# A change to a kernel

A Trainium2 kernel in raw Bass. Each change is traced through the code before it is run; then its result is given, and at the end why.

## The inputs

From the reference program:

~~~python
kernel_name = 'mk_seq_postln_d1_jaxref_r4_90f761'
_drawn_inputs = setup_inputs
def setup_inputs(seed: int=0):
    np.random.seed(seed)
    _w = jnp.asarray
    def _L0_attn_setup():
        import jax, jax.numpy as jnp
        import numpy as np
        NUM_HEADS = 16
        ATT_WINDOW = 128
        GLOBAL_SIZE = 64
        key = jax.random.key(seed)
        ks = jax.random.split(key, 10)
        B, S, HID = (1, 512, 256)
        w = lambda k: jax.random.normal(k, (HID, HID), jnp.float32) * 0.02
        b = lambda k: jax.random.normal(k, (HID,), jnp.float32) * 0.02
        return {'x': jax.random.normal(ks[0], (B, S, HID), jnp.float32), 'wq': w(ks[1]), 'bq': b(ks[2]), 'wk': w(ks[3]), 'bk': b(ks[4]), 'wv': w(ks[5]), 'bv': b(ks[6]), 'wo': w(ks[7]), 'bo': b(ks[8])}
    _L0_attn_in = _L0_attn_setup()
    def _L0_ffn_setup():
        import jax, jax.numpy as jnp
        import numpy as np
        B, T, D, E, H = (8, 512, 256, 8, 64)
        LN_EPS = 1e-05
        key = jax.random.key(seed)
        ks = jax.random.split(key, 4)
        return {'x': jax.random.normal(ks[0], (B, T, D), dtype=jnp.float32), 'Wg': jax.random.normal(ks[1], (E, D), dtype=jnp.float32) * 0.02, 'ln_scale': jnp.ones((E, D), dtype=jnp.float32), 'ln_bias': jnp.zeros((E, D), dtype=jnp.float32), 'W1': jax.random.normal(ks[2], (E, D, H), dtype=jnp.float32) * 0.02, 'b1': jnp.zeros((E, H), dtype=jnp.float32), 'W2': jax.random.normal(ks[3], (E, H, D), dtype=jnp.float32) * 0.02, 'b2': jnp.zeros((E, D), dtype=jnp.float32)}
    _L0_ffn_in = _L0_ffn_setup()
    _d = {'L0_attn_x': _L0_attn_in['x'], 'L0_attn_wq': _L0_attn_in['wq'], 'L0_attn_bq': _L0_attn_in['bq'], 'L0_attn_wk': _L0_attn_in['wk'], 'L0_attn_bk': _L0_attn_in['bk'], 'L0_attn_wv': _L0_attn_in['wv'], 'L0_attn_bv': _L0_attn_in['bv'], 'L0_attn_wo': _L0_attn_in['wo'], 'L0_attn_bo': _L0_attn_in['bo'], 'L0_ffn_Wg': _L0_ffn_in['Wg'], 'L0_ffn_ln_scale': _L0_ffn_in['ln_scale'], 'L0_ffn_ln_bias': _L0_ffn_in['ln_bias'], 'L0_ffn_W1': _L0_ffn_in['W1'], 'L0_ffn_b1': _L0_ffn_in['b1'], 'L0_ffn_W2': _L0_ffn_in['W2'], 'L0_ffn_b2': _L0_ffn_in['b2']}
    _x0 = _d['L0_attn_x']
    _d['L0_attn_x'] = jax.random.normal(jax.random.fold_in(jax.random.key(seed), 1), (2, 2048, 256), dtype=_x0.dtype)
    del _x0
    return _d
def setup_inputs(seed=0):
    import zlib
    import numpy as np
    out = dict(_drawn_inputs(seed))
    spreads = {'L0_ffn_ln_scale': (1.0, 0.6),
     'L0_ffn_ln_bias': (0.0, 2.0),
     'L0_ffn_b1': (0.0, 0.8),
     'L0_ffn_b2': (0.0, 0.1)}
    factors = {'L0_attn_wq': 8.0,
     'L0_attn_bq': 8.0,
     'L0_attn_wk': 8.0,
     'L0_attn_bk': 40.745,
     'L0_attn_wv': 8.0,
     'L0_attn_bv': 4.929,
     'L0_attn_wo': 5.678,
     'L0_attn_bo': 5.328}
    for name, (base, spread) in spreads.items():
        noise = np.random.default_rng([zlib.crc32(name.encode()), seed]).standard_normal(out[name].shape)
        drawn = base * np.exp(spread * noise) if base else spread * noise
        out[name] = jnp.asarray(drawn.astype(out[name].dtype))
    for name, factor in factors.items():
        out[name] = (out[name] * factor).astype(out[name].dtype)
    return out
~~~

## The kernel

This version passes the check below. Parts that the changes do not touch are left out, as marked.

~~~python
import concourse.bass as bass
from concourse import mybir
from contextlib import ExitStack
def windowed_attention_then_top1_experts(
    nc: bass.Bass,
    x_dram: bass.AP,
    wq_dram: bass.AP,
    bq_dram: bass.AP,
    wk_dram: bass.AP,
    bk_dram: bass.AP,
    wv_dram: bass.AP,
    bv_dram: bass.AP,
# ... lines 13 to 22 left out
):
# ... lines 24 to 30 left out
    P = 128
    B, S, HID = x_dram.shape
# ... lines 33 to 38 left out
    NW = B * S // WINDOW
    WPB = S // WINDOW
    KC = HID // P
# ... lines 42 to 50 left out
    EXPERTS, _, EH = w1_dram.shape
# ... lines 52 to 63 left out
    with ctx:
        def sb(name, shape, dt=fp32):
            return ctx.enter_context(nc.sbuf_tensor(name, shape, dt))
        def sem(name):
            return ctx.enter_context(nc.semaphore(name))
        SLOTS = 4
        ROUNDS = NW // (2 * QUADS)
        ohT = sb("ohT", [P, 2, GT], bf16)
        with ExitStack() as first:
            def early_sb(name, shape, dt=fp32):
                return first.enter_context(nc.sbuf_tensor(name, shape, dt))
            w_raw = early_sb("w_raw", [P, 4, KC, HID])
            dg = early_sb("dg", [P, UNITS, HPU * P])
            probs = early_sb("probs", [P, UNITS, HPU * P])
            xg = early_sb("xg", [P, HID])
            xgT = early_sb("xgT", [P, KC, P])
            cid = early_sb("cid", [P, P], i32)
            cbits = early_sb("cbits", [P, P], i32)
            cvals = early_sb("cvals", [P, P])
            colbits = early_sb("colbits", [P, 2, 2 * NW], i32)
            colvals = early_sb("colvals", [P, 2, 2 * NW])
        w1_part = [sb(f"w1_part{i}", [P, KC, EXPERTS * EH], fp32r) for i in range(2)]
# ... lines 86 to 93 stand in the diff
        ident = sb("ident", [P, P])
        ident_b = sb("ident_b", [P, P], bf16)
        pid = sb("pid", [P, 1], i32)
        pbits = sb("pbits", [P, 9], i32)
        pvals = sb("pvals", [P, 9])
        is_glob = sb("is_glob", [P, 1])
        tokens = sb("tokens", [P, 2 * NW])
        rest_mask = sb("rest_mask", [P, 2, 2 * NW])
        row_of = sb("row_of", [P, 3])
        q_scale = sb("q_scale", [P, 2, P])
        global_keys = sb("global_keys", [P, P])
        lift_row = sb("lift_row", [P, HPU + 2])
        lift = sb("lift", [P, HPU, P], fp32r)
        zeros16 = sb("zeros16", [P, HEADS])
# ... lines 108 to 115 left out
        with ExitStack() as attention_only:
            xs = attention_only.enter_context(nc.sbuf_tensor("xs", [P, 2, HID], fp32))
            xT = attention_only.enter_context(nc.sbuf_tensor("xT", [P, 2, KC, P], fp32))
# ... lines 119 to 183 left out
        ps = ctx.enter_context(nc.psum_tensor("ps", [P, 8, 512], fp32))
        ps_all = ps[:, 0:UNITS, :].rearrange("p u (j k) -> p (u j) k", k=P)
        ps_xq = ps[:, 4, :]
        ps_kv = ps[:, 5, :]
# ... lines 188 to 204 left out
            if not isinstance(count, int) or count > 0:
                eng.wait_ge(s, count)
        def upto(n):
            return min(n, NW) if isinstance(n, int) else n
        ld_xg, ld_bo, ld_gate, ld_w1, ld_w2, ld_b = (
            sem(n) for n in ("ld_xg", "ld_bo", "ld_gate", "ld_w1", "ld_w2", "ld_b"))
        ld_w = [sem(f"ld_proj{i}") for i in range(4)]
        ld_x = [sem(f"ld_x{i}") for i in range(ROUNDS)]
        pool_const = sem("pool_const")
        dve_const = sem("dve_const")
        va_zero = sem("va_zero")
        late_const = sem("late_const")
        consts_ready = sem("consts_ready")
        table_zero = sem("table_zero")
# ... lines 219 to 226 stand in the diff
        xgT_ready = sem("xgT_ready")
        qg_in_psum = sem("qg_in_psum")
        kg_in_psum = sem("kg_in_psum")
        vg_in_psum = sem("vg_in_psum")
        qgf_ready, qg_high_ready, qg_ready = (sem(n) for n in ("qgf_ready", "qg_high_ready", "qg_ready"))
        kg_high_ready, kg_ready = (sem(n) for n in ("kg_high_ready", "kg_ready"))
        vg_ready = sem("vg_ready")
        bias_in_psum = sem("bias_in_psum")
        out_bias_ready = sem("out_bias_ready")
        b1_in_psum = sem("b1_in_psum")
        w1_ready = sem("w1_ready")
        gs_in_psum = sem("gs_in_psum")
        gs_scaled = sem("gs_scaled")
        gs_max = sem("gs_max")
# ... lines 241 to 250 left out
        rest_stored = sem("rest_stored")
        guards_in_table = sem("guards_in_table")
        rest_in_table = [sem(f"rest_in_table{i}") for i in range(ROUNDS)]
        first_sums_in_table = sem("first_sums_in_table")
        other_sums_in_table = sem("other_sums_in_table")
        xsum_in_psum = sem("xsum_in_psum")
        xsum_ready = sem("xsum_ready")
        x_rest_in_psum = sem("x_rest_in_psum")
        x_rest_ready = sem("x_rest_ready")
        v_rest_in_psum = sem("v_rest_in_psum")
        v_rest_ready = sem("v_rest_ready")
        g_rest_in_psum = sem("g_rest_in_psum")
        g_rest_scaled = sem("g_rest_scaled")
        b2_ready = sem("b2_ready")
        ffn_w_ready = sem("ffn_w_ready")
# ... lines 266 to 273 stand in the diff
        q_ready = sem("q_ready")
        k_in_psum = sem("k_in_psum")
        v_in_psum = sem("v_in_psum")
        k_high_ready = sem("k_high_ready")
        k_ready = sem("k_ready")
        v_ready = sem("v_ready")
        scores_in_psum = sem("scores_in_psum")
        max_ready = sem("max_ready")
        guard_ready = sem("guard_ready")
        bound_high_ready = sem("bound_high_ready")
        bound_low_ready = sem("bound_low_ready")
        boundsT_in_psum = sem("boundsT_in_psum")
        boundsT_ready = sem("boundsT_ready")
        turned_scores_in_psum = sem("turned_scores_in_psum")
# ... lines 288 to 336 left out
        WQ, WK, WV, WO = range(4)
# ... lines 338 to 341 left out
        AHEAD = 2
# ... lines 343 to 369 left out
        def _(sp):
            sp.dma_start(xg[:], x_dram.rearrange("b (g s) d -> (b g) s d", s=STRIDE)[:, 0, :]).then_inc(ld_xg, 16)
            def load_w(i, w):
                sp.dma_start(w_raw[:, i, :, :], w.rearrange("(c p) n -> p c n", p=P)).then_inc(ld_w[i], 16)
            load_w(WQ, wq_dram)
            load_w(WK, wk_dram)
            def load_x(w, p):
                need(sp, xT_in_psum, w - 1)
                sp.dma_start(xs[:, p, :], x_w[:, bass.ds(w, 1), :]).then_inc(xs_ready[p], 16)
# ... lines 379 to 381 left out
            def rest_to_table(g):
                sp.dma_start(table[:].rearrange("p (w c) -> p w c", c=EXW)[:, g * k:(g + 1) * k, 0:NV],
                             rest_dram.rearrange("(w k) c -> k w c", k=2)[0:1, g * k:(g + 1) * k, :]
                             .broadcast_to([P, k, NV])).then_inc(rest_in_table[g], 16)
            def sums_to_table(g):
                sp.wait_ge(rest_in_table[g], 16)
                sp.dma_start(to_table[:, g * k:(g + 1) * k, 0:NV],
                             by_window[:, g * k:(g + 1) * k, 0:NV]).then_inc(other_sums_in_table if g else first_sums_in_table, 16)
            def step(t, s, steady=False):
                if live(t + 5, steady):
                    load_x(t + 5, (s + 1) % 2)
                if not steady and t == 0:
                    sp.wait_ge(v_rest_ready, 1)
                    sp.dma_start(rest_dram, v_rest[:]).then_inc(rest_stored, 16)
                    sp.wait_ge(rest_stored, 16)
                    rest_to_table(0)
                    sp.wait_ge(g_sums_ready, 1)
                    sp.dma_start(scratch[:, 0:NV], g_row[:, 0:NV]).then_inc(g_stored, 16)
                    sp.wait_ge(g_stored, 32)
                    sums_to_table(0)
                if not steady and 1 <= t < ROUNDS:
                    rest_to_table(t)
                if not steady and 1 < t <= ROUNDS - 1:
                    sums_to_table(t - 1)
                if not steady and t == ROUNDS - 1:
# ... lines 407 to 413 stand in the diff
            load_w(WO, wo_dram)
            load_x(1, 1)
            for c in range(KC):
                sp.dma_start(w1[:, c, :, :], w1_dram[:, c * P:(c + 1) * P, :].rearrange("e p h -> p e h")).then_inc(ld_w1, 16)
            sp.dma_start(out_bias[:], bo_dram.rearrange("(a n) -> a n", a=1).broadcast_to([P, HID])).then_inc(ld_bo, 16)
            for w in (2, 3):
                load_x(w, w % 2)
            sp.wait_ge(g_bound, 1)
            sp.dma_start(scratch[:, NV:EXW], g_row[:, NV:EXW]).then_inc(g_stored, 16)
            sp.wait_ge(g_stored, 16)
            sp.wait_ge(table_zero, 1)
            sp.dma_start(to_table[:, :, NV:EXW], by_window[:, :, NV:EXW]).then_inc(guards_in_table, 16)
            load_x(4, 0)
            for r in range(3):
                sp.dma_start(b2_f[EXPERTS * r:EXPERTS * (r + 1), :], b2_dram).then_inc(ld_b, 16)
            attention_steps(sp, step, first=0)
            def step(n, p, steady=False):
                out_t = out_dram.rearrange("b (w p) d -> p (b w) d", p=P)
                if not steady and n == NG + 1:
                    for j in range(2):
                        half = slice(j * TG // 2, (j + 1) * TG // 2)
                        sp.wait_ge(last_out_ready, j + 1)
                        sp.dma_start(out_t[:, (n - 2) * TG:(n - 1) * TG, :][:, half, :], yout[:, p, half, :]).then_inc(stored[p], 16)
                elif live_group(n - 2, steady):
                    sp.wait_ge(yout_ready, n - 1)
                    sp.dma_start(out_t[:, bass.ds((n - 2) * TG, TG), :], yout[:, p, :, :]).then_inc(stored[p], 16)
            expert_steps(sp, step)
            sp.wait_ge(stored[0], 16 * (NG // 2))
            sp.wait_ge(stored[1], 16 * (NG // 2 + 1))
        @block.gpsimd
        def _(pool):
            pool.memset(zeros16[:], 0.0).then_inc(pool_const, 1)
            pool.memset(ident[:], 0.0).then_inc(pool_const, 1)
            pool.iota(pid[:], pattern=[[0, 1]], base=0, channel_multiplier=1).then_inc(pool_const, 1)
            pool.iota(cid[:], pattern=[[1, P]], base=0, channel_multiplier=0).then_inc(pool_const, 1)
            pool.wait_ge(pool_const, 4)
            pool.affine_select(out=ident[:], in_=ident[:], compare_op=ALU.not_equal, fill=1.0, base=0,
                               pattern=[[-1, P]], channel_multiplier=1).then_inc(pool_const, 1)
            pool.memset(global_keys[:], 0.0).then_inc(pool_const, 1)
            pool.memset(bounds[:], 0.0).then_inc(pool_const, 1)
            pool.memset(tokens[:], 0.0).then_inc(pool_const, 1)
            pool.wait_ge(pool_const, 8)
            pool.memset(global_keys[:, 0:P:STRIDE], 1.0).then_inc(pool_const, 1)
            pool.memset(tokens[:, NW - 2:NW - 1], 1.0).then_inc(pool_const, 1)
            pool.memset(table[:].rearrange("p (w c) -> p w c", c=EXW)[:, :, NV:EXW], 0.0).then_inc(table_zero, 1)
# ... lines 459 to 467 stand in the diff
            def take_low(n, p, pair):
                half = slice(pair * 2 * P, (pair + 1) * 2 * P)
                need(pool, h_in_psum, 4 * (n - 1))
                pool.wait_ge(high_ready, 2 * n + pair + 1)
                pool.tensor_tensor(xh_part[1][:, p, :, half], xhT[:, p, :, half], xh_part[0][:, p, :, half].bitcast(fp32),
                                   ALU.subtract).then_inc(low_ready, 1)
# ... lines 474 to 481 stand in the diff
                    pool.wait_ge(first_sums_in_table, 16)
                    pool.tensor_tensor(wide(rest[:, p, :]), wide(table[:, bass.ds((t - 2) * EXW, NV)]),
                                       e_val[:, p, :].unsqueeze(2).broadcast_to([P, HEADS, VA]), ALU.mult).then_inc(rest_ready, 1)
                if cur:
                    pool.wait_ge(guard_ready, t + 1)
                    pool.wait_ge(bound_high_ready, t + 1)
                    pool.tensor_tensor(by_quad(bounds[:], HPU), guard[:, p, :].rearrange("p (u j) -> p u j", j=HPU),
                                       by_quad(bounds[:], 0), ALU.subtract).then_inc(bound_low_ready, 1)
                    need(pool, e_ready, t - 1)
                    pool.wait_ge(guards_in_table, 16)
                    pool.tensor_tensor(e_arg[:, p, :], table[:, bass.ds(t * EXW + NV, HEADS)], guard[:, p, :],
                                       ALU.subtract).then_inc(e_arg_ready, 1)
                if older:
                    pool.wait_ge(stats_ready, t - 3)
                if pp:
                    need(pool, residual_ready, t - 3)
                    need(pool, aT_in_psum, t - 3)
                    pool.wait_ge(rden_ready, t - 1)
                    pool.tensor_tensor(attn[:, p, :].rearrange("p (h e) -> p h e", e=DH),
                                       wide(num[:, p, :])[:, :, 0:DH],
                                       rden[:, p, :].unsqueeze(2).broadcast_to([P, HEADS, DH]), ALU.mult).then_inc(attn_ready, 1)
                    pool.wait_ge(out_bias_ready, 1)
                    pool.tensor_tensor(biased[:, p, :], row(rows, t - 2, HID), out_bias[:], ALU.add).then_inc(biased_ready, 1)
                if older:
                    pool.tensor_tensor(row(rows, t - 4, HID), residual[:, p, :],
                                       mean_var[:, p, 0:1].broadcast_to([P, HID]), ALU.subtract).then_inc(centred, 1)
# ... lines 508 to 521 stand in the diff
            pool.memset(ohT[:], 0.0).then_inc(late_const, 1)
            pool.memset(b2_stack[:], 0.0).then_inc(late_const, 1)
            pool.wait_ge(late_const, 4)
            pool.memset(others_off[0:EXPERTS], CUT).then_inc(late_const, 1)
            pool.affine_select(out=ident_b[:], in_=ident_b[:], compare_op=ALU.not_equal, fill=1.0, base=0,
                               pattern=[[-1, P]], channel_multiplier=1).then_inc(late_const, 1)
            off = others_off[0:EXPERTS].rearrange("r c (k h) -> r c k h", k=EPC)
            pool.wait_ge(late_const, 6)
            pool.affine_select(out=off, in_=off, compare_op=ALU.not_equal, fill=0.0, base=0,
                               pattern=[[-EPC, FC], [-1, EPC], [0, EH]], channel_multiplier=1).then_inc(late_const, 1)
            pool.iota(rank_i[:], pattern=[[-1, EXPERTS]], base=EXPERTS, channel_multiplier=0).then_inc(late_const, 1)
            attention_steps(pool, step, first=0, split=2 * SLOTS, between=lambda: pool.wait_ge(other_sums_in_table, 16 * (ROUNDS - 1)))
            pool.wait_ge(w2_high_ready, 1)
            pool.tensor_tensor(w2_part[1][:], w2[:], w2_part[0][:].bitcast(fp32), ALU.subtract).then_inc(w2_low_ready, 1)
            def step(n, p, steady=False):
                pp = live_group(n - 2, steady) and (steady or n < NG + 1)
                if pp:
                    need(pool, stored[p], 16 * ((n - 2) // 2))
                    pool.wait_ge(ystat_ready, n - 1)
                    pool.tensor_tensor(yout[:, p, :, :], ysum[:, p, :, :], ystat[:, p, :, 0:1].broadcast_to([P, TG, HID]),
                                       ALU.subtract).then_inc(y_centred, 1)
                for c in range(2):
                    if live_group(n, steady):
                        pool.wait_ge(hm_high_ready, 4 * n + c + 1)
                        pool.tensor_tensor(hm_part[1][:, p, c, :], hT[:, c, :], hm_part[0][:, p, c, :].bitcast(fp32),
                                           ALU.subtract).then_inc(hm_low_ready[0], 1)
# ... lines 548 to 556 left out
        def _(act):
            for i, src in enumerate((wg_dram, ln_scale_dram, ln_bias_dram)):
                act.dma_start(vec_rows[EXPERTS * i:EXPERTS * (i + 1), :], src).then_inc(ld_gate, 16)
            for i, src in enumerate((bq_dram, bk_dram)):
# ... lines 561 to 565 left out
            act.activation(e_val[:, 0, :], zeros16[:], ACT.Exp)
            rows_v = rows[:].rearrange("p (w d) -> p w d", d=HID)
            def load_rows(i):
                k = NW // ROUNDS
                act.dma_start(rows_v[:, i * k:(i + 1) * k, :], x_w[:, i * k:(i + 1) * k, :]).then_inc(ld_x[i], 16)
            def copy(dst, src):
                return act.activation(dst, src, ACT.Copy)
            def key_high(s, bank):
                for c in range(KC):
                    last = act.activation(k_part[0][:, s, c, :], bank[:, c * P:(c + 1) * P], ACT.Identity, bias=bk_col[:, c:c + 1])
                return last
            def query_high(s):
                return copy(q_part[0][:, s], qf[:])
            def turned_x(w, p):
# ... lines 580 to 586 stand in the diff
                key_high(s, ps_kv).then_inc(k_high_ready, 1)
            def values_of(w, s):
                act.wait_ge(v_in_psum, w + 1)
                need(act, pv_in_psum, w - 3)
                copy(padded(va[:, s, :])[:, :, 0:DH],
                     ps_kv[:, HID:2 * HID].rearrange("p (h e) -> p h e", e=DH)).then_inc(v_ready, 1)
            def queries_of(w, s):
                need(act, turned_scores_in_psum, w - 3)
                act.wait_ge(qf_ready, w + 1)
                query_high(s).then_inc(q_high_ready, 1)
            act.wait_ge(xgT_in_psum, 1)
            copy(xgT[:].rearrange("p c n -> p (c n)"), ps[:, 5, 0:HID]).then_inc(xgT_ready, 1)
            load_rows(0)
            act.wait_ge(vecT_in_psum, 1)
            copy(b1[:], ps[:, 4, KC * NVEC:KC * NVEC + FC])
            copy(vecT[:].rearrange("p c n -> p (c n)"), ps[:, 4, 0:KC * NVEC]).then_inc(vecT_ready, 1)
            act.wait_ge(kg_in_psum, 1)
            act.wait_ge(vecT_ready, 1)
            key_high(GSLOT, ps[:, 7, :]).then_inc(kg_high_ready, 1)
            turned_x(0, 0)
            load_rows(1)
# ... lines 608 to 622 stand in the diff
            act.wait_ge(vg_in_psum, 1)
            copy(padded(vg)[:, :, 0:DH], ps[:, 6, HID:2 * HID].rearrange("p (h e) -> p h e", e=DH)).then_inc(vg_ready, 1)
            values_of(0, 0)
            load_rows(3)
            turned_x(1, 1)
            keys_of(1, 1)
            queries_of(1, 1)
            values_of(1, 1)
            act.wait_ge(g_bound, 1)
            act.activation(eg[:], g_row[:, NV:EXW], ACT.Exp, scale=-1.0).then_inc(eg_ready, 1)
            def scale_rows(n, pair):
                for j in (2 * pair, 2 * pair + 1):
                    w = TG * n + j
                    act.activation(xh[:, j, :], row(rows, w, HID), ACT.Copy, scale=rs2[:, bass.ds(w, 1)]).then_inc(xh_ready, 1)
# ... lines 637 to 650 left out
            def hidden_high(n, p, c):
                need(act, y_in_psum, 4 * (n - 1))
                act.wait_ge(h_ready, 4 * n + c + 1)
                copy(hm_part[0][:, p, c, :], hT[:, c, :]).then_inc(hm_high_ready, 1)
            def keep_logits(n):
                need(act, z_in_psum, n)
                act.wait_ge(zT_in_psum, n + 1)
                copy(zT[:], group_banks(n)[2][:, 0:P]).then_inc(zT_ready, 1)
# ... lines 659 to 663 left out
            def step(t, s, steady=False):
                p = s % 2
                ahead, cur, prev, pp, old = (live(t + k, steady) for k in (AHEAD, 0, -1, -2, -3))
                if ahead:
                    turned_x(t + AHEAD, p)
                if old:
                    need(act, o_in_psum, t - 3)
                    act.wait_ge(aT_in_psum, t - 2)
                    copy(aT[:].rearrange("p c n -> p (c n)"), ps_rao[:, 0:HID]).then_inc(aT_ready, 1)
                if not steady and t == 0:
                    act.wait_ge(xsum_in_psum, 1)
                    copy(pvT[:], ps_rao).then_inc(xsum_ready, 1)
                if not steady and t == 1:
                    act.wait_ge(g_pv, 1)
                    copy(pvT[:], ps_pv).then_inc(g_pvT_ready, 1)
                if pp:
                    need(act, sums_in_psum, t - 2)
                    act.wait_ge(pv_in_psum, t - 1)
                    copy(pvT[:], ps_pv).then_inc(pvT_ready, 1)
# ... lines 683 to 686 left out
                if ahead:
                    keys_of(t + AHEAD, (s + AHEAD) % SLOTS)
# ... lines 689 to 695 left out
                if not steady and t == 0:
# ... lines 697 to 700 left out
                    copy(x_rest[:].rearrange("p c n -> p (c n)"), ps_rao[:, 0:KC * 2 * NW]).then_inc(x_rest_ready, 1)
                if cur:
                    need(act, turned_scores_in_psum, t)
                    act.wait_ge(boundsT_in_psum, t + 1)
                    copy(boundsT[:], ps_pv[:, 0:P]).then_inc(boundsT_ready, 1)
                if ahead:
                    values_of(t + AHEAD, (s + AHEAD) % SLOTS)
                    queries_of(t + AHEAD, (s + AHEAD) % SLOTS)
# ... lines 709 to 723 left out
                if not steady and t == NW + 2:
                    act.wait_ge(turned_scores_in_psum, NW)
                    act.wait_ge(ld_w2, 16)
                    copy(w2_part[0][:], w2[:]).then_inc(w2_high_ready, 1)
# ... lines 728 to 747 left out
        def _(dve):
# ... lines 749 to 782 left out
            def put_weight(i):
                dve.wait_ge(wT_in_psum, i + 1)
                for c in range(KC):
                    last = dve.tensor_copy(wT[:, i, c, :].rearrange("p (o u m) -> p o u m", o=KC, u=QUADS),
# ... lines 787 to 798 left out
            for k in range(2):
                dve.scalar_tensor_tensor(rest_mask[:, k, :], colvals[:, 0, :], row_of[:, 1:2], rest_mask[:, k, :],
                                         ALU.is_equal, ALU.subtract)
# ... lines 802 to 805 left out
            def key_low(s, bank):
                for c in range(KC):
                    last = dve.scalar_tensor_tensor(k_part[1][:, s, c, :], bank[:, c * P:(c + 1) * P], bk_col[:, c:c + 1],
                                                    k_part[0][:, s, c, :].bitcast(fp32), ALU.add, ALU.subtract)
                return last
            def queries_of(w):
                need(dve, q_ready, w)
                dve.wait_ge(q_in_psum, w + 1)
                queries(0, ps_xq[:, HID:2 * HID])
                queries(1, ps_xq[:, HID:2 * HID]).then_inc(qf_ready, 1)
            def keys_of(w, s):
                dve.wait_ge(k_high_ready, w + 1)
                key_low(s, ps_kv).then_inc(k_ready, 1)
# ... lines 819 to 825 left out
            dve.tensor_tensor(q_part[1][:, GSLOT], qf[:], q_part[0][:, GSLOT].bitcast(fp32), ALU.subtract).then_inc(qg_ready, 1)
# ... lines 827 to 849 left out
            for b in range(B):
                dve.tensor_tensor(in_batch(b, dg_all), in_batch(b, dg_all),
                                  g_row[b * GLOBALS:(b + 1) * GLOBALS, NV:EXW].unsqueeze(2).broadcast_to(per_batch),
                                  ALU.subtract).then_inc(gs_shifted, 1)
# ... lines 854 to 858 left out
            for k in range(EPC):
                part = slice(k * EH, (k + 1) * EH)
                last = dve.tensor_tensor(b1s[part, :], ps[part, 7, HID + k:HID + EPC * FC:EPC], b1[part, :], ALU.add)
            last.then_inc(ffn_w_ready, 1)
            dve.tensor_tensor(out_bias[:], ps_pv[:, 0:HID], out_bias[:], ALU.add).then_inc(out_bias_ready, 1)
            for j in range(HPU):
                dve.scalar_tensor_tensor(lift[:, j, :], global_keys[:], lift_row[:, HPU + 1:HPU + 2],
                                         lift_row[:, j:j + 1].broadcast_to([P, P]), ALU.mult, ALU.subtract)
# ... lines 867 to 878 left out
            def factors(first, end, k0, k1):
                part = slice(first, end)
                var = stats[:].rearrange("p (w s) -> p w s", s=2)[:, part, 1]
                n, r = NEWTON_STEPS, rs1[:, part]
                for k in range(k0, k1):
                    if k == 0:
                        dve.wait_ge(moments_ready, end)
                        last = dve.tensor_scalar(nx[:, part], var, EPS, None, ALU.add)
                    else:
                        dve.wait_ge(ln_step, (0 if first == 0 else FACTOR_STEPS - 1) + k)
                    if 1 <= k <= n:
                        last = newton_of(k - 1, nx[:, part], r, nt[:, part])
                    if k == n + 1:
                        last = dve.tensor_tensor(var1[:, part], r, r, ALU.mult)
                    if k == n + 2:
                        last = dve.tensor_tensor(var1[:, part], var1[:, part], var, ALU.mult)
                    if k == n + 3:
                        last = dve.tensor_scalar(var1[:, part], var1[:, part], EPS, None, ALU.add)
                    if n + 4 <= k < FACTOR_STEPS - 1:
                        last = newton_of(k - n - 4, var1[:, part], rs2[:, part], nt[:, part])
                    if k == FACTOR_STEPS - 1:
                        last = dve.tensor_tensor(rs2[:, part], r, rs2[:, part], ALU.mult)
# ... lines 901 to 926 left out
            def step(t, s, steady=False):
                p = s % 2
                ahead, cur, pp, old, older = (live(t + k, steady) for k in (AHEAD, 0, -2, -3, -4))
# ... lines 930 to 955 left out
                if ahead:
                    queries_of(t + AHEAD)
                    keys_of(t + AHEAD, (s + AHEAD) % SLOTS)
# ... lines 959 to 998 left out
                if not steady and t == NW - 1:
                    for k in range(ROUTE_STEPS):
                        route(k, 0)
                    for pair in range(2):
                        half = slice(pair * 2 * P, (pair + 1) * 2 * P)
                        dve.tensor_tensor(xh_part[1][:, 0, :, half], xhT[:, 0, :, half], xh_part[0][:, 0, :, half].bitcast(fp32),
                                          ALU.subtract).then_inc(low_ready, 1)
# ... lines 1006 to 1010 left out
            def split_first_layer(k):
# ... lines 1012 to 1019 left out
                if k == 2:
                    dve.tensor_tensor(low[:], w1s, high[:].bitcast(fp32), ALU.subtract).then_inc(w1_ready, 1)
            def stack_second_bias():
# ... lines 1023 to 1026 left out
                link(dve.tensor_tensor(b2_t[0], b2_f, b2_h[:, 0, :], ALU.subtract))
                link(dve.tensor_copy(b2_h[:, 1, :], b2_t[0]))
                link(dve.tensor_tensor(b2_t[1], b2_t[0], b2_h[:, 1, :], ALU.subtract))
# ... lines 1030 to 1037 left out
            def step(n, p, steady=False):
# ... lines 1039 to 1066 left out
                def hidden_low(m, pm, c):
                    dve.wait_ge(hm_high_ready, 4 * m + c + 1)
                    dve.tensor_tensor(hm_part[1][:, pm, c, :], hT[:, c, :], hm_part[0][:, pm, c, :].bitcast(fp32),
                                      ALU.subtract).then_inc(hm_low_ready[1], 1)
# ... lines 1071 to 1092 left out
                if not steady and n == NG + 1:
                    need(dve, stored[p], 16 * ((n - 2) // 2))
                    dve.wait_ge(yrs_ready, n - 1)
                    for j in range(TG):
                        last = dve.tensor_scalar(yout[:, p, j, :], ysum[:, p, j, :], ystat[:, p, j, 0:1], yrs[:, p, j:j + 1],
                                                 ALU.subtract, ALU.mult)
# ... lines 1099 to 1106 left out
        def _(pe):
            mm = nc.tensor.matmul
            def product(out, lhsT, rhs):
                for c in range(KC):
                    last = mm(out, lhsT(c), rhs(c), start=(c == 0), stop=(c == KC - 1))
                return last
            pe.wait_ge(pool_const, 5)
            pe.wait_ge(ld_xg, 16)
            for c in range(KC):
                last = nc.tensor.transpose(ps[:, 5, c * P:(c + 1) * P], xg[:, c * P:(c + 1) * P], ident[:])
            last.then_inc(xgT_in_psum, 1)
            def turn_weight(i):
                pe.wait_ge(ld_w[i], 16)
                for oc in range(KC):
                    for ic in range(KC):
                        last = nc.tensor.transpose(ps[:, i, ic * HID + oc * P:ic * HID + (oc + 1) * P],
# ... lines 1123 to 1133 stand in the diff
                        for i, (x, y) in enumerate(SPLIT):
                            for u in range(UNITS):
                                last = mm(ps[:, u, (2 * c + a) * P:(2 * c + a + 1) * P], q_part[x][quad(u), s, c, a, :],
                                          k_part[y][quad(u), s, c, :], start=(i == 0), stop=(i == 2), tile_position=(32 * u, 0))
                return last
            def turned_scores(s):
                for c in range(KC):
                    for i, (x, y) in enumerate(SPLIT):
                        for u in range(UNITS):
                            mm(ps[:, u, 2 * c * P:(2 * c + 2) * P], k_part[y][quad(u), s, c, :],
                               q_part[x][quad(u), s, c, :, :].rearrange("p a n -> p (a n)"),
                               start=(i == 0), stop=False, tile_position=(32 * u, 0))
                    for a in range(2):
                        for u in range(UNITS):
                            last = mm(ps[:, u, (2 * c + a) * P:(2 * c + a + 1) * P], lift[quad(u), 2 * c + a, :],
                                      boundsT[quad(u), :], start=False, stop=(a == 1), tile_position=(32 * u, 0))
                return last
            def weigh(values, weights):
                for u in range(UNITS):
                    for j in range(HPU):
                        h = HPU * u + j
                        last = mm(ps_pv[quad(j), u * P:(u + 1) * P], values[:, h * VP:(h + 1) * VP],
                                  weights[:, u, j * P:(j + 1) * P], start=True, stop=True, tile_position=(0, 32 * j))
                return last
            def turn_sums():
                for u in range(UNITS):
                    last = nc.tensor.transpose(ps_pv[:, u * P:(u + 1) * P], pvT[:, u * P:(u + 1) * P], ident[:])
                return last
            def turn_x(w, p):
                need(pe, qf_ready, w)
                pe.wait_ge(xs_ready[p], 16 * (w // 2 + 1))
                for c in range(KC):
                    last = nc.tensor.transpose(ps_xq[:, c * P:(c + 1) * P], xs[:, p, c * P:(c + 1) * P], ident[:])
# ... lines 1167 to 1173 stand in the diff
                last.then_inc(q_in_psum, 1)
            def keys_of(w, p):
                need(pe, v_ready, w)
                for o in range(KC):
# ... lines 1178 to 1187 stand in the diff
                need(pe, xhT_ready, 2 * n + pair if not isinstance(n, int) or n > 0 else 0)
                pe.wait_ge(xh_ready, 4 * n + 2 * pair + 2)
                for j in range(2):
                    for k in range(KC):
                        last = nc.tensor.transpose(group_banks(n)[pair][:, (j * KC + k) * P:(j * KC + k + 1) * P],
                                                   xh[:, 2 * pair + j, k * P:(k + 1) * P], ident[:])
                last.then_inc(xhT_in_psum, 1)
            def logits(n, p):
                pe.wait_ge(xhT_ready, 2 * n + 2)
                need(pe, ohT_ready, n)
                for k in range(KC):
                    for j in range(TG):
                        last = mm(group_banks(n)[2][quad(j), 0:P], gate[:, k, :], xhT[:, p, k, j * P:(j + 1) * P],
                                  start=(k == 0), stop=(k == KC - 1), tile_position=(0, 32 * j))
# ... lines 1202 to 1211 left out
            def sum_windows():
                pe.wait_ge(vg_ready, 1)
                for r in range(ROUNDS):
                    pe.wait_ge(ld_x[r], 16)
                    for j in range(QUADS):
                        pair = QUADS * r + j
                        last = mm(ps_rao[quad(j), :], tokens[:, NW - 2 - 2 * r:2 * NW - 2 - 2 * r], rows[:, 2 * pair * HID:2 * (pair + 1) * HID],
                                  start=(r == 0), stop=(r == ROUNDS - 1), tile_position=(0, 32 * j))
                last.then_inc(xsum_in_psum, 1)
            def rest_of_windows():
                pe.wait_ge(xsum_ready, 1)
                for c in range(KC):
                    for k in range(2):
                        last = mm(ps_rao[:, 2 * NW * c:2 * NW * (c + 1)], pvT[:, k * HID + c * P:k * HID + (c + 1) * P], rest_mask[:, k, :],
                                  start=(k == 0), stop=(k == 1))
                last.then_inc(x_rest_in_psum, 1)
            def values_of_rest():
                pe.wait_ge(x_rest_ready, 1)
                for c in range(KC):
                    last = mm(ps_rao[0:2 * NW, P:P + HID], x_rest[:, c, :], wT[:, WV, c, :], start=(c == 0), stop=(c == KC - 1))
                last.then_inc(v_rest_in_psum, 1)
            def first_layer(n, p, c):
# ... lines 1234 to 1239 left out
                terms = [(k, a, b) for k in range(KC) for a, b in SPLIT]
                for i, (k, a, b) in enumerate(terms):
                    mm(ps[:, c, :], w1_part[a][:, k, c * P:(c + 1) * P],
# ... lines 1243 to 1245 left out
                mm(ps[:, c, :], others_off[:, c, :], ohT[:, p, :], start=False, stop=True).then_inc(h_in_psum, 1)
            def step(t, s, steady=False):
                p = s % 2
                ahead, cur, prev, pp, old = (live(t + k, steady) for k in (AHEAD, 0, -1, -2, -3))
# ... lines 1250 to 1265 left out
                if ahead:
                    queries_of(t + AHEAD, p)
                    keys_of(t + AHEAD, p)
# ... lines 1269 to 1283 left out
                if not steady and t == 1:
                    pe.wait_ge(v_rest_ready, 1)
                    mm(ps_rao[:, 0:NV], of_window[:], v_rest[:], start=True, stop=True).then_inc(g_rest_in_psum, 1)
# ... lines 1287 to 1295 left out
                if old:
                    pe.wait_ge(aT_ready, t - 2)
                    product(ps_rao[:, HID:2 * HID], lambda c: aT[:, c, :], lambda c: wT[:, WO, c, :]).then_inc(o_in_psum, 1)
                if not steady and t == NW - 1:
                    turn_logits(0)
                if not steady and t == NW:
                    turn_onehot(0)
                if not steady and t == NW + 1:
                    pe.wait_ge(probs_ready, 2 * NW)
                    first_layer(0, 0, 0)
                if cur:
                    if not steady and t == 0:
                        pe.wait_ge(out_bias_ready, 1)
                    if not steady and t == 1:
                        pe.wait_ge(g_sums_ready, 1)
                    need(pe, num_ready, t - 1)
                    pe.wait_ge(bound_high_ready, t + 1)
# ... lines 1313 to 1319 stand in the diff
                    need(pe, residual_ready, t - 2)
                    pe.wait_ge(attn_ready, t - 1)
                    for c in range(KC):
                        last = nc.tensor.transpose(ps_rao[:, c * P:(c + 1) * P], attn[:, p, c * P:(c + 1) * P], ident[:])
                    last.then_inc(aT_in_psum, 1)
                if live(t + 3, steady):
                    turn_x(t + 3, 1 - p)
                if not steady and t == NW + 1:
                    first_layer(0, 0, 1)
            turn_weight(WQ)
            turn_weight(WK)
            pe.wait_ge(ld_gate, 112)
            for c in range(KC):
                last = nc.tensor.transpose(ps[:, 4, c * NVEC:(c + 1) * NVEC],
# ... lines 1334 to 1338 left out
            for o in range(KC):
                last = product(ps[:, 7, o * P:(o + 1) * P], lambda c: wT[:, WK, c, o * P:(o + 1) * P], lambda c: xgT[:, c, :])
            last.then_inc(kg_in_psum, 1)
            for o in range(KC):
                last = product(ps[:, 6, o * P:(o + 1) * P], lambda c: wT[:, WQ, c, o * P:(o + 1) * P], lambda c: xgT[:, c, :])
            last.then_inc(qg_in_psum, 1)
            pe.wait_ge(vecT_ready, 1)
            turn_x(0, 0)
            turn_weight(WV)
            turn_weight(WO)
            queries_of(0, 0)
            keys_of(0, 0)
            pe.wait_ge(qgf_ready, 1)
            pe.wait_ge(wvo_ready, 2)
            product(ps[:, 6, HID:2 * HID], lambda c: xgT[:, c, :], lambda c: wT[:, WV, c, :]).then_inc(vg_in_psum, 1)
            pe.wait_ge(qg_ready, 1)
# ... lines 1355 to 1362 stand in the diff
            product(ps_pv[:, 0:HID], lambda c: bv_wide[:, c, :], lambda c: wT[:, WO, c, :]).then_inc(bias_in_psum, 1)
            pe.wait_ge(ld_w1, 16 * KC)
            for f in range(FC):
                last = product(ps_pv[:, HID + f * EPC:HID + (f + 1) * EPC],
# ... lines 1367 to 1373 stand in the diff
                nxt, cur, prev = (live_group(n + k, steady) for k in (1, 0, -1))
                for c in range(FC):
                    if cur:
                        if steady or n > 0 or c > 1:
                            first_layer(n, p, c)
                    if nxt and c < 2:
                        turn_rows(n + 1, c)
                    if nxt and c == 3:
                        turn_onehot(n + 1)
                    if nxt and c == 2:
                        logits(n + 1, 1 - p)
                        if not prev:
                            turn_logits(n + 1)
                    if prev:
# ... lines 1388 to 1392 left out
                        for f in range(FC):
                            if c == 0:
                                pe.wait_ge(hm_low_ready[f // 2], 2 * (n - 1) + f % 2 + 1)
                            for i, (a, b) in enumerate(SPLIT):
                                mm(y, hm_part[a][:, 1 - p, f, c * P:(c + 1) * P], w2_part[b][:, f, :],
                                   start=(f == 0 and i == 0), stop=False)
                        mm(y, ohT[:, 1 - p, c * P:(c + 1) * P], b2_stack[:], start=False, stop=True).then_inc(y_in_psum, 1)
# ... lines 1400 to 1406 left out
def kernel(**inputs):
# ... lines 1408 to 1417 left out
    for i, (shape, dtype) in enumerate(_OUTS):
# ... lines 1419 to 1424 left out
~~~

## The check

Each version is built for the chip and then run in the instruction-level simulator with its race detector on. The run must end, and the outputs must be finite and agree with the reference within bounds. A version can fail by a data race, a semaphore race, a deadlock, NaN or inf, wrong values, a read of memory that it has not written, or a refusal by the build. The simulator fills memory that was never written with NaN and refuses most reads of bytes that still belong to an earlier tile.

## Change 1, to the kernel above

~~~diff
--- before.py
+++ after.py
@@ -86,8 +86,6 @@
         xh_parts = sb("xh_parts", [P, 2, 2, KC, GT], fp32r)
         xh_part = [xh_parts[:, :, i] for i in range(2)]
         sb("rest_of_first", [P, 2 * HID])
-        x_part = [sb(f"x_part{i}", [P, KC, P], fp32r) for i in range(2)]
-        wv_part = [sb(f"wv_part{i}", [P, KC, HID], fp32r) for i in range(2)]
         rows = sb("rows", [P, NW * HID])
         wT = sb("wT", [P, 4, KC, HID])
         out_bias = sb("out_bias", [P, HID])
@@ -219,8 +217,6 @@
         wT_in_psum = sem("wT_in_psum")
         wqk_ready = sem("wqk_ready")
         wvo_ready = sem("wvo_ready")
-        wvo_high_ready = sem("wvo_high_ready")
-        wvo_low_ready = sem("wvo_low_ready")
         vecT_in_psum = sem("vecT_in_psum")
         vecT_ready = sem("vecT_ready")
         xgT_in_psum = sem("xgT_in_psum")
@@ -266,8 +262,6 @@
         xs_ready = [sem("xs_ready0"), sem("xs_ready1")]
         xT_in_psum = sem("xT_in_psum")
         xT_ready = sem("xT_ready")
-        x_high_ready = sem("x_high_ready")
-        x_low_ready = sem("x_low_ready")
         q_in_psum = sem("q_in_psum")
         qf_ready = sem("qf_ready")
         q_high_ready = sem("q_high_ready")
@@ -407,7 +401,6 @@
                     sums_to_table(t)
                 if not steady and t == NW - AHEAD:
                     sp.wait_ge(v_in_psum, NW)
-                    sp.wait_ge(x_low_ready, NW)
                     sp.dma_start(w2[:], w2_dram.rearrange("(c e) h d -> (e h) c d", e=EPC)).then_inc(ld_w2, 16)
             load_x(0, 0)
             load_w(WV, wv_dram)
@@ -459,9 +452,6 @@
             pool.memset(va[:], 0.0).then_inc(va_zero, 1)
             pool.wait_ge(va_zero, 1)
             pool.memset(padded(va[:].rearrange("p b n -> p (b n)"))[:, :, DH:VA], 1.0).then_inc(va_zero, 1)
-            def x_low(w, p):
-                pool.wait_ge(x_high_ready, w + 1)
-                pool.tensor_tensor(x_part[1][:], xT[:, p, :, :], x_part[0][:].bitcast(fp32), ALU.subtract).then_inc(x_low_ready, 1)
             def q_low(w, s):
                 pool.wait_ge(q_high_ready, w + 1)
                 pool.tensor_tensor(q_part[1][:, s], qf[:], q_part[0][:, s].bitcast(fp32), ALU.subtract).then_inc(q_ready, 1)
@@ -474,8 +464,6 @@
             def step(t, s, steady=False):
                 p = s % 2
                 ahead, cur, pp, old, older = (live(t + k, steady) for k in (AHEAD, 0, -2, -3, -4))
-                if ahead:
-                    x_low(t + AHEAD, p)
                 if pp:
                     need(pool, num_ready, t - 3)
                     pool.wait_ge(e_ready, t - 1)
@@ -508,14 +496,7 @@
                 if ahead:
                     need(pool, turned_scores_in_psum, t - 1)
                     q_low(t + AHEAD, (s + AHEAD) % SLOTS)
-            def w_low(i):
-                pool.wait_ge(wvo_high_ready, i + 1)
-                part = wv_part
-                pool.tensor_tensor(part[1][:], wT[:, WV + i, :, :], part[0][:].bitcast(fp32), ALU.subtract).then_inc(wvo_low_ready, 1)
-            w_low(0)
-            x_low(0, 0)
             q_low(0, 0)
-            x_low(1, 1)
             q_low(1, 1)
             pool.memset(ident_b[:], 0.0).then_inc(late_const, 1)
             pool.memset(others_off[:], 0.0).then_inc(late_const, 1)
@@ -580,7 +561,6 @@
                 act.wait_ge(xT_in_psum, w + 1)
                 need(act, v_in_psum, w)
                 copy(xT[:, p, :, :].rearrange("p c n -> p (c n)"), ps_xq[:, 0:HID]).then_inc(xT_ready, 1)
-                copy(x_part[0][:].rearrange("p c n -> p (c n)"), ps_xq[:, 0:HID]).then_inc(x_high_ready, 1)
             def keys_of(w, s):
                 need(act, turned_scores_in_psum, w - 3)
                 act.wait_ge(k_in_psum, w + 1)
@@ -608,15 +588,11 @@
             def wide_weight(i):
                 act.wait_ge(wT_in_psum, i + 1)
                 copy(wT[:, i, :, :].rearrange("p c n -> p (c n)"), ps[:, i, :]).then_inc(wvo_ready, 1)
-            def weight_high(i, part):
-                act.wait_ge(wvo_ready, i + 1)
-                copy(part[0][:], wT[:, WV + i, :, :]).then_inc(wvo_high_ready, 1)
             act.wait_ge(qgf_ready, 1)
             query_high(GSLOT).then_inc(qg_high_ready, 1)
             wide_weight(WV)
             wide_weight(WO)
             keys_of(0, 0)
-            weight_high(0, wv_part)
             queries_of(0, 0)
             load_rows(2)
             act.wait_ge(va_zero, 2)
@@ -1123,11 +1099,6 @@
                                                    w_raw[:, i, oc, ic * P:(ic + 1) * P], ident[:])
                 last.then_inc(wT_in_psum, 1)
             SPLIT = ((0, 0), (1, 0), (0, 1))
-            def split_product(out, rows_part, w_part):
-                terms = [(a, b, c) for a, b in SPLIT for c in range(KC)]
-                for i, (a, b, c) in enumerate(terms):
-                    last = mm(out, rows_part[a][:, c, :], w_part[b][:, c, :], start=(i == 0), stop=(i == len(terms) - 1))
-                return last
             def scores(s):
                 for c in range(KC):
                     for a in range(2):
@@ -1167,7 +1138,6 @@
                 last.then_inc(xT_in_psum, 1)
             def queries_of(w, p):
                 pe.wait_ge(xT_ready, w + 1)
-                pe.wait_ge(x_high_ready, w + 1)
                 for o in range(KC):
                     last = product(ps_xq[:, HID + o * P:HID + (o + 1) * P], lambda c: wT[:, WQ, c, o * P:(o + 1) * P],
                                    lambda c: xT[:, p, c, :])
@@ -1178,10 +1148,9 @@
                     last = product(ps_kv[:, o * P:(o + 1) * P], lambda c: wT[:, WK, c, o * P:(o + 1) * P],
                                    lambda c: xT[:, p, c, :])
                 last.then_inc(k_in_psum, 1)
-            def values_of(w):
+            def values_of(w, p):
                 pe.wait_ge(k_ready, w + 1)
-                pe.wait_ge(x_low_ready, w + 1)
-                split_product(ps_kv[:, HID:2 * HID], x_part, wv_part).then_inc(v_in_psum, 1)
+                product(ps_kv[:, HID:2 * HID], lambda c: xT[:, p, c, :], lambda c: wT[:, WV, c, :]).then_inc(v_in_psum, 1)
             def turn_rows(n, pair):
                 if isinstance(n, int) and n == 1 and pair == 0:
                     pe.wait_ge(residual_ready, NW)
@@ -1313,7 +1282,7 @@
                     pe.wait_ge(bound_low_ready, t + 1)
                     nc.tensor.transpose(ps_pv[:, 0:P], bounds[:], ident[:]).then_inc(boundsT_in_psum, 1)
                 if ahead:
-                    values_of(t + AHEAD)
+                    values_of(t + AHEAD, p)
                 if not steady and t == 0:
                     values_of_rest()
                 if pp:
@@ -1355,8 +1324,7 @@
             pe.wait_ge(kg_ready, 1)
             scores(GSLOT).then_inc(gs_in_psum, 1)
             turn_x(1, 1)
-            pe.wait_ge(wvo_low_ready, 1)
-            values_of(0)
+            values_of(0, 0)
             queries_of(1, 1)
             keys_of(1, 1)
             pe.wait_ge(consts_ready, 1)
@@ -1367,7 +1335,7 @@
                                lambda c: w1[:, c, f * EPC:(f + 1) * EPC, :].rearrange("p e h -> p (e h)"),
                                lambda c: vecT[:, c, 2 * EXPERTS + f * EPC:2 * EXPERTS + (f + 1) * EPC])
             last.then_inc(b1_in_psum, 1)
-            values_of(1)
+            values_of(1, 1)
             turn_x(2, 0)
             attention_steps(pe, step, first=0)
             def step(n, p, steady=False):
~~~

### Trace

1. The hunks, in order.
 - Buffers: `x_part` (two fp32r tiles `[P, KC, P]`) and `wv_part` (two fp32r tiles `[P, KC, HID]`) go. They stood between `rest_of_first` and `rows`.
 - Semaphores: `wvo_high_ready`, `wvo_low_ready`, `x_high_ready` and `x_low_ready` go.
 - SP: the wait `x_low_ready, NW` before the `w2` load goes.
 - Pool: `x_low`, `w_low` and their calls go.
 - ACT: the second copy in `turned_x` and `weight_high` go.
 - PE: `split_product` goes, and so does the `x_high_ready` wait in `queries_of`. `values_of(w, p)` now multiplies `xT[:, p]` by `wT[:, WV]` into `ps_kv[:, HID:2 * HID]`, bank 5. Callers pass `p`, 0 or 1, and the `wvo_low_ready` wait goes.

2. Is `wT[:, WV]` written before PE reads it in `values_of(0, 0)`? ACT's `wide_weight` writes it and increments `wvo_ready`. PE has `pe.wait_ge(wvo_ready, 2)` ahead of the vg product, which comes before `values_of(0, 0)`. Both the WV and WO copies are complete by then. Closed.

3. Is `xT[:, p]` written in time? `values_of(0, 0)` follows `queries_of(0, 0)`, which waits `xT_ready >= 1`. `values_of(1, 1)` follows `queries_of(1, 1)`, which waits for 2. At t = 10, `queries_of(12, 0)` waits for 13 and `values_of(12, 0)` comes later in that same step. The last is w = 31 at t = 29, p = 1, after `xT_ready >= 32`.

4. Can ACT overwrite `xT[:, p]` while values still read it? `turned_x(w, p)` has `need(act, v_in_psum, w)`, so values 0..w-1 are complete. The slot held w-2: for w = 2, `v_in_psum >= 2` covers windows 0 and 1; for w = 12 it covers up to 11. Closed, with one window to spare.

5. Bank 4: the removed ACT copy was the second reader of `ps_xq[:, 0:HID]`. The remaining copy signals `xT_ready`, which PE awaits before writing queries into the bank. `turn_x(w)` waits `qf_ready >= w`, by which time DVE's read of window w-1 is done.
 Bank 5: `values_of(w)` waits `k_ready >= w + 1`. DVE increments that only after `k_high_ready`, so both readers of the keys are finished. `keys_of(w)` waits `v_ready >= w`. Neither bank gains a collision.

6. Operands: `product` uses fp32 `xT` as stationary `[P, P]` and `wT[:, WV, c, :]` as moving `[P, 256]`, the same kinds as in the vg product. The output of 256 fp32 fits half of one 2 KiB bank. Start at c = 0 and stop at c = 1 form a closed group. Full fp32 in place of the three-term split should not lose accuracy.

7. SP's `w2` load: does it need the lost wait? The former Pool reader of `xT` is gone. PE's last read of `xT` is `values_of(31)`, covered by `v_in_psum, NW`. The place of `w2` is in lines left out; for the `xT` bytes, the remaining wait suffices.

8. The deleted allocations also held space. What lies under them? The `first` stack is entered after `ohT` and closed before `w1_part`, so its bytes are handed out again. Sizes per partition, with NW = 2 * 2048 / 128 = 32, KC = 2, UNITS = 4, HPU = 4:
 - `w_raw` 4*2*256*4 = 8192, offsets 0 to 8192
 - `dg` 8192, to 16384
 - `probs` 8192, to 24576
 - `xg` 1024, to 25600
 - `xgT` 1024, to 26624
 - `cid` 512, `cbits` 512, `cvals` 512, to 28160
 - `colbits` 2*64*4 = 512, to 28672
 - `colvals` 512, to 29184

9. The tiles placed over them: `w1_part` 2 * 2*512*4 = 8192, exactly `w_raw`. `xh_parts` 2*2*2*512*4 = 16384, to 24576, exactly `dg` and `probs`. `rest_of_first` 2048, to 26624, exactly `xg` and `xgT`. The exact fits confirm this layout.
 Before the change, `x_part` took 2*1024 to 28672, `wv_part` 2*2048 to 32768, and `rows` began at 32768, past 29184.
 After the change `rows` begins at 26624. Its first 2560 bytes are `cid`, `cbits`, `cvals`, `colbits` and `colvals`: windows 0, 1 and half of 2.

10. Correction to step 9's size of `w1_part`: EXPERTS * EH is 8 * 64 = 512, times KC = 2 and 4 bytes gives 4096 each, 8192 together. The figure stands.

11. When are those bytes written as `rows`? `load_rows(0)` issues `act.dma_start(rows_v[:, 0:8, :], ...)`, k = 32 / 4 = 8 windows, 8192 bytes from the start of `rows`. ACT issues it after `act.wait_ge(xgT_in_psum, 1)` and the `xgT` copy. `xgT_in_psum` comes from PE transposes that waited only `pool_const >= 5` and `ld_xg >= 16`.

12. When are they used as constants? DVE runs `dve.scalar_tensor_tensor(rest_mask[:, k, :], colvals[:, 0, :], row_of[:, 1:2], ...)` for k = 0, 1. Is that ordered before the DMA? The `pool_const` chain orders Pool's `cid` iota ahead of it, but carries nothing from DVE. In the printed ACT stream no wait on a DVE semaphore precedes `load_rows(0)`; the first, on `qgf_ready`, comes later. Lines 561 to 565 of ACT are left out, as are most of DVE's constant lines. The printed chain gives no order in either direction.

13. Was this overlap harmless earlier? The old first writer of the region was the `x_part[0]` copy in `turned_x(0, 0)`, after `kg_in_psum`, well behind DVE's early weight work. The `rows` DMA starts much sooner. The Trainium skill's DMA page says only the full completion count tells that data has landed. `ld_x[0]` is awaited by PE in `sum_windows`, which does nothing for DVE's `colvals` read.

14. Weighing: the values arithmetic, its semaphores and its banks close in steps 2 to 6. The fault is in placement: removing the two tiles slides `rows` down onto live constant scratch. The `rows` DMA and DVE's accesses to `colvals` touch the same SBUF bytes with nothing printed between them, on every schedule. Corrupted masks could follow, but the unordered pair is met first by the race detector. A data race is forecast.

Verdict before the run: it fails with a data race (chance of passing: 7 in 100).

### Result

The version failed with a data race.

~~~text
RaceCondition: Single-core race (core 0)
WRITE(rows) without proper synchronization with prior op READ(cid) which is DVE instruction #12, but this WRITE is only synchronized with DVE instructions through #0. The current op is SDMA packets on HWDGE queue of Activation (qActDynamicHW) engines 0,1,2,3,4,5,6,7,8,9,10,11,12,13,14,15 (#7 on engine 0).
Prior Instruction I-1807 : DVE TensorScalarPtr out=[dt.int32@cbits_set:[[128, 128], [1, 128]]] in=[dt.int32@cid_set:[[128, 128], [1, 128]], 2] op0=AluOpType.logical_shift_right reverse0=False op1=AluOpType.bypass reverse1=False apply_transpose=False is_tensor_scalar_addr=False is_scalar_tensor_tensor=False is_tensor_tensor_scan=False negate_second_output=False  update:S[dve_const]++1
Current Instruction I-897 : ACT DMACopy out=[dt.float32@rows_set:[[8192, 128], [256, 8], [1, 256]]] in=[dt.float32@in_L0_attn_x_dram_set:[[256, 128], [32768, 8], [1, 256]]] queue=qActDynamicHW mode=Copy oob_is_err=True cce_op=AluOpType.bypass single_packet=False ant_dge_precooked=True  update:S[ld_x0]+=16
~~~

## Trying a fix

Steps 8 to 14 found this fault. The write is the Activation-queue DMA of `load_rows(0)` (`ld_x0`); the prior read is DVE's shift of `cid` into `cbits`, instruction #12, against synchronization through #0. `rows` must again begin no lower than byte 29184.

~~~diff
--- before.py
+++ after.py
@@ -86,5 +86,5 @@
         xh_parts = sb("xh_parts", [P, 2, 2, KC, GT], fp32r)
         xh_part = [xh_parts[:, :, i] for i in range(2)]
-        sb("rest_of_first", [P, 2 * HID])
+        sb("rest_of_first", [P, 2 * HID + 3 * P + 8 * NW])
         rows = sb("rows", [P, NW * HID])
         wT = sb("wT", [P, 4, KC, HID])
~~~

The filler grows to 512 + 384 + 256 = 1152 fp32, 4608 bytes, so from 24576 it ends at 29184, exactly behind `colvals`. `rows` then overlaps none of the scratch, and nothing writes the filler. It adds 2560 bytes where the change freed 6144, so space should not run out. The risk left is an ordering that the removed waits carried for left-out lines; the printed ones have their own waits. A pass is likely. Chance of passing: 88 in 100.

The patched version passed the check.

The pass confirms the placement: with `rows` back at 29184 the race is gone, a cure that adds no wait and gives up 2560 of the 6144 bytes freed. "`rows` must again begin no lower than byte 29184" is too strong: a wait in ACT for DVE's scratch reads, with `load_rows(0)` moved behind that wait and the `vecT` copy, would also order the pair. The try could not read the left-out lines; the pass shows only that the check found no ordering missing there. The patched version was not run on a chip.

## Why change 1 failed

The deciding rule comes from the message: a write to reused bytes must be synchronized with the prior read of them. Before the change `x_part` and `wv_part` kept `rows` off the scratch. `x_part[0]` lay on the bytes of `cid`, and its first write came later in ACT's stream, in `turned_x(0, 0)` after `kg_in_psum`.

A chip is exposed too: the Trainium skill's architecture page calls unsynced concurrent access a real hazard, and a DMA landing before DVE's read would put values of x in place of the column numbers that it shifts into `cbits`. How often it would land there was not measured.

The trace in hindsight. Steps 8, 9, 11 and 12 decided it, and their byte sums, recounted, hold. Step 12 tested `colvals`; the message names `cid`, another tile in the same 2560 bytes. Step 12 rested partly on left-out ACT and DVE lines; "only synchronized with DVE instructions through #0" settles that doubt. Step 8 used unprinted values of `UNITS` and `HPU`, and step 9 an unprinted `GT` of 512; the hit on `cid` and the pass of the patched version support them. Step 13's account of the earlier order leans on unprinted DVE lines.

To carry over. When a change deletes or shrinks buffers allocated after a closed scope, re-add the offsets of everything behind them: a later tile may slide onto the scope's bytes and be written, by a DMA or an engine, without being ordered after the last uses of the old tiles.
